# A change to a kernel

A Trainium2 kernel in raw Bass. Each change is traced through the code before it is run; then its result is given, and at the end why.

## The inputs

From the reference program:

~~~python
kernel_name = 'mk_flamingo_gated_d2_seqx_r8_0dd4af'
~~~

The reference program's inputs, by name, type and shape:

~~~text
x: float32 [16, 128, 128]
ctx_1024: float32 [16, 128, 128]
g_xattn: float32 [2]
g_ffn: float32 [2]
L0_xattn_Wk_w: float32 [128, 128]
L0_xattn_Wk_b: float32 [128]
L0_xattn_Wq_w: float32 [128, 128]
L0_xattn_Wq_b: float32 [128]
L0_xattn_Wv_w: float32 [128, 128]
L0_xattn_Wv_b: float32 [128]
L0_xattn_Wo_w: float32 [128, 128]
L0_xattn_Wo_b: float32 [128]
L0_ffn_gate_kernel: float32 [128, 8]
L0_ffn_w0_kernel: float32 [8, 128, 256]
L0_ffn_w1_kernel: float32 [8, 128, 256]
L0_ffn_wo_kernel: float32 [8, 256, 128]
L1_xattn_w_cq: float32 [128]
L1_xattn_b_cq: float32 []
L1_xattn_w_c: float32 [128]
L1_xattn_b_c: float32 []
L1_xattn_w_q: float32 [128]
L1_xattn_b_q: float32 []
L1_xattn_W_l: float32 [128, 512]
L1_xattn_b_l: float32 [128]
L1_ffn_w_gate: float32 [512, 128]
L1_ffn_w_up: float32 [512, 128]
L1_ffn_w_down: float32 [128, 512]
~~~

## The kernel

This version passes the check below. Parts that the changes do not touch are left out, as marked.

~~~python
from contextlib import ExitStack
import concourse.bass as bass
from concourse import mybir
ALU = mybir.AluOpType
ACT = mybir.ActivationFunctionType
AX = mybir.AxisListType
F32 = mybir.dt.float32
F32R = mybir.dt.float32r
BF16 = mybir.dt.bfloat16
U32 = mybir.dt.uint32
P = 128
BATCH = 16
PAIRS = BATCH // 2
TOK = 2 * P
HEADS = 16
DH = P // HEADS
HALF = P // 2
EXPERTS = 8
# ... lines 19 to 24 stand in the diff
NI = INNER // P
EPS = 1e-5
# ... lines 27 to 57 stand in the diff
    "dve.m_h": (265, 276, 289, 313, 325, 335, 345, 362, 363), "dve.logits": 272, "dve.top2": 280,
    "dve.weights": 292, "dve.weights_sum": 295, "dve.y": (299, 314, 323, 330, 339, 357, 364, 367),
    "dve.f_max": 393, "dve.f_ainv": 400, "dve.f_max_max": 409, "dve.f_q2c": 428, "dve.x3": 440,
    "dve.g_amax": 455, "dve.g_clamp": 459, "dve.g_scales": 462, "dve.g_q": 470, "dve.g_u": (477, 484, 499, 517),
# ... lines 62 to 67 stand in the diff
        self.c = c
# ... lines 69 to 76 stand in the diff
        return slice(self.c, self.c + 1)
def order(engine):
    steps = []
    for step, at in AT.items():
# ... lines 81 to 87 stand in the diff
    if value > 0:
        eng.wait_ge(sem, value)
def build(nc, A, out):
    ctx = ExitStack()
    with ctx:
        def sb(name, shape, dt=F32):
            return ctx.enter_context(nc.sbuf_tensor(name, shape, dt))
        def bank(name, shape=(P, 512)):
            return ctx.enter_context(nc.psum_tensor(name, list(shape), F32))
        def sem(name):
            return ctx.enter_context(nc.semaphore(name))
        wqkv_raw = sb("wqkv_raw", [P, 3, P])
        wqkv_hi = sb("wqkv_hi", [P, 3, P], F32R)
        wqkv_lo = sb("wqkv_lo", [P, 3, P], F32R)
        bqk = sb("bqk", [P, 2])
        bv_row = sb("bv_row", [1, P])
        wo_t = sb("wo_t", [P, P])
        bo_row = sb("bo_row", [1, P])
        gains = sb("gains", [P, 4])
        th = sb("th", [P, 4])
        th_half = sb("th_half", [P, 1])
        w01_raw = sb("w01_raw", [P, 2, TILES * P])
        w01_hi = sb("w01_hi", [P, 2, TILES * P], F32R)
        w01_lo = sb("w01_lo", [P, 2, TILES * P], F32R)
        wdn = sb("wdn", [P, TILES, P])
        gate_raw = sb("gate_raw", [P, EXPERTS])
        gate_hi = sb("gate_hi", [P, EXPERTS], F32R)
        gate_lo = sb("gate_lo", [P, EXPERTS], F32R)
        wcq = sb("wcq", [P, 3])
        bsum3 = sb("bsum3", [P, 3])
        bsum = sb("bsum", [P, 1])
        wl = sb("wl", [P, 4, P])
        bl_all = sb("bl_all", [P, P])
        wf_raw = sb("wf_raw", [P, 3, INNER])
        wf_r = sb("wf_r", [P, 3, INNER])
        wf_t = sb("wf_t", [P, 3, INNER])
        wf_q = sb("wf_q", [P, 3, INNER], BF16)
        wabs = sb("wabs", [P, 3])
        wmean = sb("wmean", [P, 3])
        wscale = sb("wscale", [P, 3])
        cg = sb("cg", [P, 3])
        ident = sb("ident", [P, P])
        ident_bf = sb("ident_bf", [P, P], BF16)
        ones = sb("ones", [P, P])
# ... lines 132 to 136 left out
        expert_no = sb("expert_no", [P, EXPERTS])
# ... lines 138 to 145 stand in the diff
        a_xn = sb("a_xn", [P, 2, P])
        a_xhi = sb("a_xhi", [P, TOK], F32R)
        a_xlo = sb("a_xlo", [P, TOK], F32R)
        qk_parts = sb("qk_parts", [P, 2, 3, TOK], BF16)
        qk_rest = sb("qk_rest", [P, 2, TOK])
        k_rows = sb("k_rows", [P, HEADS // 2, TOK], BF16)
        q_rows = sb("q_rows", [P, HEADS // 2, TOK], BF16)
        v_diag = sb("v_diag", [P, 2, HEADS // 4, 4 * VSTEP])
# ... lines 154 to 160 stand in the diff
        m_st = sb("m_st", [P, 2, 6])
# ... lines 162 to 232 left out
        ps_d = bank("ps_d")
# ... lines 234 to 240 stand in the diff
        parts_out = [sem("k_parts_out"), sem("q_parts_out")]
        rows_in = [sem("k_rows_in"), sem("q_rows_in")]
        stored = sem("stored")
# ... lines 244 to 250 stand in the diff
        s_cthi = sem("s_cthi"); s_ctlo = sem("s_ctlo")
        s_proj = [sem("s_k"), sem("s_q")]
        s_p1 = [sem("s_k1"), sem("s_q1")]
        s_rest = [sem("s_krest"), sem("s_qrest")]
        s_p2 = [sem("s_k2"), sem("s_q2")]
# ... lines 256 to 262 stand in the diff
        s_gate = sem("s_gate"); s_log = sem("s_log"); s_top = sem("s_top"); s_topi = sem("s_topi")
# ... lines 264 to 290 left out
                wait(eng, s_mh, q.count(len(DVE_TILES), DVE_TILES.index(k) + 1))
# ... lines 292 to 321 stand in the diff
                    wait(sp, s_ctlo, q.count(1, 1))
# ... lines 323 to 354 stand in the diff
                if p := due(now, "sp.load_f"):
                    wait(sp, s_fq, p.before().count(1, 1))
                    sp.dma_start(ctx_in[:], c_d[p.rows()].rearrange("o s b d -> s (o b) d")).then_inc(ld_f, 16)
# ... lines 358 to 364 left out
        def _(pool):
# ... lines 366 to 381 left out
            def rstd(p, s_mv, s_rs, mv, rs):
                pool.wait_ge(s_mv, p.count(2, 2))
                pool.tensor_tensor(rs[:, 0], mv[:, :, 1], eps_col[:], ALU.add).then_inc(s_rs, 1)
                pool.tensor_tensor(rs[:, 1], mv[:, :, 0], minus_ones[:], ALU.mult).then_inc(s_rs, 1)
                pool.wait_ge(s_rs, p.count(4, 1))
                pool.tensor_tensor(rs[:, 2], rs[:, 0], minus_half[:], ALU.pow).then_inc(s_rs, 1)
# ... lines 388 to 397 stand in the diff
                    if p := due(now, "pool.part3", n):
# ... lines 399 to 408 stand in the diff
                        pool.wait_ge(s_z1, p.count(len(POOL_TILES), n + 1))
                        wait(pool, s_dn, p.count(EXPERTS, k // TPE - 1))
                        pool.tensor_tensor(m_h[:, k % 4], m_u[:, k % 2], m_z1[:, n % 2],
                                           ALU.mult).then_inc(s_mhp, 1)
# ... lines 413 to 438 left out
                if p := due(now, "pool.f_prod"):
                    pool.wait_ge(s_fc2, p.count(1, 1))
                    wait(pool, s_fz, p.before().count(1, 1))
                    pool.tensor_tensor(f_prod[:], f_ct[:], f_c2q[:], ALU.mult).then_inc(s_fpr, 1)
# ... lines 443 to 448 stand in the diff
                                           ALU.mult).then_inc(s_attn, 1)
        @block.scalar
        def _(act):
            act.preload_act_table(ACT.Exp)
# ... lines 453 to 478 stand in the diff
# ... lines 479 to 498 left out
# ... lines 499 to 512 stand in the diff
                        wait(act, s_mu, p.count(TILES, k - 1))
# ... lines 514 to 544 left out
                if p := due(now, "act.top_exp"):
                    act.wait_ge(s_tdf, p.count(1, 1))
                    wait(act, s_tp, p.before().count(5, 5))
# ... lines 548 to 553 stand in the diff
                    act.activation(f_ctq[:], ps_f[:, 0:TOK], ACT.Identity, scale=wcq[:, 0:1],
                                   bias=wcq[:, 1:2]).then_inc(s_fcq, 1)
# ... lines 556 to 582 left out
                if p := due(now, "act.f_c2q"):
# ... lines 584 to 586 left out
# ... lines 587 to 592 stand in the diff
# ... lines 593 to 624 left out
        def _(pe):
            def split_product(dst, hi_w, lo_w, hi_x, lo_x, start=True):
                pe.matmul(dst, hi_w, hi_x, start=start, stop=False)
                pe.matmul(dst, lo_w, hi_x, start=False, stop=False)
                return pe.matmul(dst, hi_w, lo_x, start=False, stop=True)
# ... lines 630 to 636 left out
            for now in order("pe"):
                for u in range(4):
                    if p := due(now, "pe.scores", u):
# ... lines 640 to 646 stand in the diff
                                r = slice(hq * HALF, hq * HALF + 6 * DH)
                                last = pe.matmul(ps_sc[:, hq, hp * HALF:(hp + 1) * HALF],
# ... lines 649 to 652 left out
                if p := due(now, "pe.m_xt"):
                    wait(pe, s_y, p.before().count(2 * EXPERTS, 2 * EXPERTS))
                    pe.wait_ge(s_mxn, p.count(2, 2))
                    for b in range(2):
                        last = pe.transpose(ps_d[:, b * P:(b + 1) * P], m_xn[:, b], ident[:])
                    last.then_inc(s_mxt, 1)
# ... lines 659 to 666 stand in the diff
                                             m_xlo[:, s], gate_hi[:], gate_lo[:])
                    last.then_inc(s_gate, 1)
                if p := due(now, "pe.a_xt"):
                    if p.first:
# ... lines 671 to 677 stand in the diff
                if p := due(now, "pe.kq", 0):
# ... lines 679 to 694 stand in the diff
                    if p.first:
                        pe.wait_ge(w_out, 80)
# ... lines 697 to 703 stand in the diff
# ... lines 704 to 747 left out
                if p := due(now, "pe.g_qt"):
                    pe.wait_ge(s_gq, p.count(1, 1))
                    wait(pe, s_o, p.before().count(2, 2))
                    for b in range(2):
                        last = pe.transpose(ps_g[:, b * HALF:(b + 1) * HALF].bitcast(BF16), g_q[:, b], ident_bf[:])
                    last.then_inc(s_gqt, 1)
                for u in range(4):
# ... lines 755 to 760 stand in the diff
                                             wf_q[:, n, c0:c0 + 256], start=True, stop=True)
                        last.then_inc(s_gu, 1)
# ... lines 763 to 793 left out
                for n in range(EXPERTS):
                    if p := due(now, "pe.down", n):
# ... lines 796 to 802 left out
                        for b in range(2):
                            for k in range(TPE):
                                m = TPE * n + k
                                last = pe.matmul(ps_d[:, b * P:(b + 1) * P], m_h[:, m % 4, b * P:(b + 1) * P],
                                                 wdn[:, m], start=(k == 0), stop=(k == TPE - 1))
                        last.then_inc(s_dn, 1)
                for k in range(TILES):
# ... lines 810 to 815 stand in the diff
# ... lines 816 to 819 left out
                        for n in range(2):
                            w = slice(k * P, (k + 1) * P)
                            last = split_product(ps_z[k % 2][:, n * TOK:(n + 1) * TOK], w01_hi[:, n, w],
                                                 w01_lo[:, n, w], m_xhi[:], m_xlo[:])
# ... lines 824 to 866 stand in the diff
                    dve.bn_stats(st[:, b], x[:, b]).then_inc(s_st, 1)
                for b in range(2):
# ... lines 869 to 874 stand in the diff
# ... lines 875 to 883 left out
                for u in range(4):
# ... lines 885 to 890 left out
                    if p := due(now, "dve.head_shift", u):
                        sc = ps_sc[:].rearrange("p a (h k) -> p (a h) k", k=HALF)
                        dve.wait_ge(s_hmax, p.count(4, u + 1))
                        wait(dve, s_exp, p.count(4, u - 1))
# ... lines 895 to 911 stand in the diff
                                      ALU.subtract).then_inc(s_mxlo, 1)
# ... lines 913 to 965 left out
                if p := due(now, "dve.weights_sum"):
                    dve.wait_ge(s_w12, p.count(4, 4))
                    wait(dve, s_y, p.before().count(2 * EXPERTS, 2 * EXPERTS))
                    dve.tensor_tensor(weights[:], w_first[:], w_second[:], ALU.add).then_inc(s_w, 1)
                for b in range(2):
# ... lines 971 to 976 stand in the diff
                if p := due(now, "dve.a_xlo"):
# ... lines 978 to 980 left out
                for n in range(2):
                    if p := due(now, "dve.part_rest", n):
                        dve.wait_ge(s_p1[n], p.count(1, 1))
# ... lines 984 to 991 stand in the diff
                    dve.tensor_reduce(f_nmax[:], ps_f[:, 0:TOK].rearrange("p (b q) -> p b q", b=2), AX.X, ALU.max,
# ... lines 993 to 1080 left out
    half = HEADS // 2
# ... lines 1082 to 1106 left out
~~~

## The check

Each version is built for the chip and then run in the instruction-level simulator with its race detector on. The run must end, and the outputs must be finite and agree with the reference within bounds. A version can fail by a data race, a semaphore race, a deadlock, NaN or inf, wrong values, a read of memory that it has not written, or a refusal by the build. The simulator fills memory that was never written with NaN and refuses most reads of bytes that still belong to an earlier tile.

## Change 1, to the kernel above

~~~diff
--- before.py
+++ after.py
@@ -19,6 +19,8 @@
 HID = 256
 TILES = EXPERTS * HID // P
 TPE = HID // P
+HALF_W = TILES * P // 2
+SUM_DVE = {0: (1, 3)}
 POOL_TILES = (1, 3, 5, 7, 9, 11, 13)
 DVE_TILES = tuple(k for k in range(TILES) if k not in POOL_TILES)
 INNER = 512
@@ -27,31 +29,32 @@
 ROUND = 1.5 * 2.0 ** 23
 QUAD = P // 4
 VSTEP = QUAD + DH
+PART_SLOTS = ((slice(0, 3), slice(3, 5), slice(5, 6)), (slice(1, 6, 2), slice(0, 5, 4), slice(2, 3)))
 SLOTS = 112
 AT = {
-    "sp.load_a": 0, "sp.store_parts": (27, 31), "sp.fetch_rows": (45, 106), "sp.load_res": 124,
+    "sp.load_a": 0, "sp.store_parts": (25, 26, 27, 29, 30, 31), "sp.fetch_rows": (45, 106), "sp.load_res": 124,
     "sp.load_f": 355, "sp.store": 553,
-    "pool.a_rstd": 30, "pool.ct_lo": 45, "pool.part3": (65, 68),
-    "pool.head_norm": (147, 178, 217, 224),
+    "pool.a_rstd": 30, "pool.ct_lo": 20, "pool.part3": (65, 68),
+    "pool.head_sum": (124, 168, 195, 208), "pool.head_norm": (147, 178, 217, 224),
     "pool.m_rstd": 255, "pool.m_h": (283, 293, 317, 327, 331, 345, 351), "pool.top_probs": 291,
     "pool.y_res": 380, "pool.f_rstd": 391, "pool.f_prod": 434,
     "pool.g_rstd": 453,
-    "act.a_norm": 31, "act.ct_hi": 40, "act.a_xhi": 44,
-    "act.part1": (47, 69), "act.part2": (53, 71), "act.head_exp": (114, 125, 168, 193), "act.v_diag": 146,
+    "act.a_norm": 31, "act.ct_hi": 12, "act.a_xhi": 44,
+    "act.part1": (34, 69), "act.part2": (42, 71), "act.head_exp": (114, 125, 168, 193), "act.v_diag": 138,
     "act.o_t": (202, 229), "act.m_norm": 259, "act.m_xhi": 262,
     "act.m_tanh": (267, 269, 272, 289, 294, 299, 310, 322, 327, 328, 330, 331, 335, 339, 352, 354),
     "act.top_exp": 292, "act.f_norm": 382, "act.f_ct": 390,
     "act.f_exp": 408, "act.f_an": 410, "act.f_at": 415, "act.f_exp_max": 424, "act.f_c2q": 429, "act.f_w4": 437,
     "act.g_norm": 449, "act.g_r": 458, "act.g_qt": 467,
     "act.g_tanh": (473, 487, 497, 521), "act.g_pr": (524, 540), "act.g_pq": (528, 544), "act.g_pt": (539, 547),
-    "pe.a_xt": 14, "pe.kq": (25, 37), "pe.scores": (90, 105, 124, 150), "pe.v": 121,
+    "pe.a_xt": 26, "pe.kq": (10, 37), "pe.scores": (90, 105, 124, 150), "pe.v": 121,
     "pe.weighted_v": (159, 167, 212, 218), "pe.out": (177, 221), "pe.m_xt": 237,
     "pe.up": (241, 242, 250, 260, 264, 269, 273, 280, 301, 306, 309, 312, 317, 322, 334, 335), "pe.gate": 243,
     "pe.down": (265, 283, 303, 308, 313, 332, 340, 346), "pe.f_ct": 365, "pe.f_scores": 375, "pe.f_at": 390,
     "pe.f_c2q": 396, "pe.f_z": 419, "pe.g_qt": 448, "pe.g_up": (456, 463, 475, 490), "pe.g_pt": (505, 526),
     "pe.g_down": (509, 529),
     "dve.a_stats": 4, "dve.m_stats": 246, "dve.f_stats": 369, "dve.g_stats": 441,
-    "dve.a_xlo": 40, "dve.part_rest": (49, 60), "dve.head_max": (116, 125, 144, 173),
+    "dve.a_xlo": 50, "dve.part_rest": (36, 60), "dve.head_max": (116, 125, 144, 173),
     "dve.head_shift": (118, 127, 147, 179), "dve.head_sum": (134, 166, 208, 216), "dve.head_inv": (135, 167, 209, 217), "dve.x1": (214, 244),
     "dve.m_xlo": 258,
     "dve.m_u": (263, 270, 274, 283, 286, 294, 312, 317, 322, 327, 332, 336, 341, 352, 360, 361),
@@ -62,6 +65,13 @@
     "dve.g_p": (478, 493, 501, 520), "dve.g_pmax": (495, 527), "dve.g_pclamp": (506, 528),
     "dve.g_pscales": (511, 533), "dve.out": (539, 542),
 }
+ONCE = {
+    "sp.w_moe": 3, "sp.w_out": 4, "sp.w_fin": 46, "sp.w_ffn": 47, "sp.w_late": 107,
+    "act.qkv_hi": 1, "act.w_hi": (60, 61, 62, 63), "act.gate_hi": 64, "act.th": 65,
+    "pool.w_lo": (69, 70), "pe.w_total": 38,
+    "dve.qkv_scale": 1, "dve.qkv_lo": 2, "dve.w_lo": (61, 62), "dve.gate_lo": 63, "dve.w_small": 64, "dve.w_abs": 65,
+    "dve.w_scale": 66, "dve.w_round": (67, 68, 69), "dve.w_clip": (70, 71),
+}
 START = tuple(SLOTS * c for c in range(PAIRS))
 class Pair:
     def __init__(self, c):
@@ -69,8 +79,8 @@
         self.first = c == 0
     def count(self, per_pair, k):
         return self.c * per_pair + k
-    def before(self):
-        return Pair(self.c - 1)
+    def before(self, n=1):
+        return Pair(self.c - n)
     def after(self):
         return Pair(self.c + 1) if self.c + 1 < PAIRS else None
     def rows(self):
@@ -81,7 +91,14 @@
         if step.startswith(engine + "."):
             for n, offset in enumerate(at if isinstance(at, tuple) else (at,)):
                 steps += [(START[c] + offset, step, n, c) for c in range(PAIRS)]
+    for step, at in ONCE.items():
+        if step.startswith(engine + "."):
+            for n, offset in enumerate(at if isinstance(at, tuple) else (at,)):
+                steps.append((offset, step, n, 0))
     return [(step, n, c) for _, step, n, c in sorted(steps)]
+def sums(c, u, dve):
+    before = [(a, b) for a in range(PAIRS) for b in range(4) if (a, b) < (c, u) and (b in SUM_DVE.get(a, ())) == dve]
+    return len(before) + 1
 def due(now, step, n=0):
     return Pair(now[2]) if now[0] == step and now[1] == n else None
 def wait(eng, sem, value):
@@ -138,8 +155,8 @@
         x_in = sb("x_in", [P, 2, P])
         x_res = sb("x_res", [P, 2, P])
         ct_in = sb("ct_in", [P, TOK])
-        ct_hi = sb("ct_hi", [P, TOK], F32R)
-        ct_lo = sb("ct_lo", [P, TOK], F32R)
+        ct_hi = sb("ct_hi", [P, 2, TOK], F32R)
+        ct_lo = sb("ct_lo", [P, 2, TOK], F32R)
         a_st = sb("a_st", [P, 2, 6])
         a_mv = sb("a_mv", [P, 2, 2])
         a_rs = sb("a_rs", [P, 4, 2])
@@ -154,7 +171,7 @@
         head_max = sb("head_max", [P, 2, HALF])
         shifted = sb("shifted", [P, 2, HEADS, HALF])
         attn = sb("attn", [P, 2, HEADS, P])
-        head_sum = sb("head_sum", [P, 2, HALF])
+        tree = sb("tree", [P, 2, 15, HALF])
         head_inv = sb("head_inv", [P, 2, HALF])
         o_t = sb("o_t", [P, 2, P])
         x1 = sb("x1", [P, 2, P])
@@ -234,7 +251,7 @@
         ps_a = bank("ps_a")
         ps_f = bank("ps_f")
         ps_g = bank("ps_g")
-        parts_dram = nc.dram_tensor("parts_dram", (2, PAIRS, P, 3, TOK), BF16, kind="Internal").ap()
+        rows_dram = nc.dram_tensor("rows_dram", (2, PAIRS, 6, P, TOK), BF16, kind="Internal").ap()
         w_attn = sem("w_attn"); w_out = sem("w_out"); w_moe = sem("w_moe"); w_late = sem("w_late")
         w_fin = sem("w_fin"); w_ffn = sem("w_ffn")
         ld_a = sem("ld_a"); ld_res = sem("ld_res"); ld_f = sem("ld_f")
@@ -244,7 +261,7 @@
         c_id = sem("c_id"); c_misc = sem("c_misc"); c_th = sem("c_th"); c_thh = sem("c_thh")
         c_zero = sem("c_zero")
         c_wq = sem("c_wq"); c_hi = sem("c_hi"); c_lo = sem("c_lo"); c_thbo = sem("c_thbo")
-        c_mhi = sem("c_mhi"); c_mlo = sem("c_mlo"); c_mlo1 = sem("c_mlo1"); c_bs = sem("c_bs")
+        c_hi0 = sem("c_hi0"); c_hi1 = sem("c_hi1"); c_ghi = sem("c_ghi"); c_glo = sem("c_glo"); c_mlo = sem("c_mlo"); c_mlo1 = sem("c_mlo1"); c_bs = sem("c_bs")
         c_abs = sem("c_abs"); c_tot = sem("c_tot"); c_wm = sem("c_wm"); c_wr = sem("c_wr")
         s_ast = sem("s_ast"); s_amv = sem("s_amv"); s_ars = sem("s_ars"); s_axn = sem("s_axn")
         s_axt = sem("s_axt"); s_axhi = sem("s_axhi"); s_axlo = sem("s_axlo")
@@ -256,7 +273,7 @@
         s_p3 = [sem("s_k3"), sem("s_q3")]
         s_v = sem("s_v"); s_vd = sem("s_vd")
         s_score = sem("s_score"); s_hmax = sem("s_hmax"); s_shift = sem("s_shift"); s_exp = sem("s_exp")
-        s_hsum = sem("s_hsum"); s_hinv = sem("s_hinv"); s_attn = sem("s_attn")
+        s_tree = sem("s_tree"); s_hsum = sem("s_hsum"); s_hinv = sem("s_hinv"); s_attn = sem("s_attn")
         s_pv = sem("s_pv"); s_ot = sem("s_ot"); s_res = sem("s_res"); s_x1 = sem("s_x1")
         s_mst = sem("s_mst"); s_mmv = sem("s_mmv"); s_mrs = sem("s_mrs"); s_mxn = sem("s_mxn")
         s_mxt = sem("s_mxt"); s_mxhi = sem("s_mxhi"); s_mxlo = sem("s_mxlo")
@@ -292,30 +309,35 @@
         block = ctx.enter_context(nc.Block())
         @block.sync
         def _(sp):
-            def last_weights():
-                sp.dma_start(wdn[:], A["wdn"].rearrange("n (t p) e -> p (n t) e", p=P)).then_inc(w_late, 16)
-                sp.dma_start(wl[:], A["wl"].rearrange("(k d) o -> d k o", d=P)).then_inc(w_late, 16)
-            def later_weights():
-                sp.dma_start(w01_raw[:, 0].rearrange("e (n h) -> e n h", n=EXPERTS),
-                             A["w0"].rearrange("n e h -> e n h")).then_inc(w_moe, 16)
-                sp.dma_start(w01_raw[:, 1].rearrange("e (n h) -> e n h", n=EXPERTS),
-                              A["w1"].rearrange("n e h -> e n h")).then_inc(w_moe, 16)
-                sp.dma_start(gate_raw[:], A["gate"]).then_inc(w_moe, 16)
-                sp.dma_start(gains[:, 0:2], A["g_xattn"].partition_broadcast(P)).then_inc(w_out, 16)
-                sp.dma_start(gains[:, 2:4], A["g_ffn"].partition_broadcast(P)).then_inc(w_out, 16)
-                sp.dma_start(bo_row[:], A["bo"].partition_broadcast(1)).then_inc(w_out, 16)
-                sp.dma_start(bv_row[:], A["bv"].partition_broadcast(1)).then_inc(w_out, 16)
-                sp.dma_start(wo_t[:], A["wo"]).then_inc(w_out, 16)
-                for i, src in enumerate(("w_cq", "w_q", "w_c")):
-                    sp.dma_start(wcq[:, i:i + 1], A[src]).then_inc(w_fin, 16)
-                for i, src in enumerate(("b_cq", "b_q", "b_c")):
-                    sp.dma_start(bsum3[:, i:i + 1], A[src].partition_broadcast(P)).then_inc(w_fin, 16)
-                sp.dma_start(bl_all[:], A["bl"].partition_broadcast(P)).then_inc(w_fin, 16)
-                sp.dma_start(wf_raw[:, 0], A["wg"]).then_inc(w_ffn, 16)
-                sp.dma_start(wf_raw[:, 1], A["wu"]).then_inc(w_ffn, 16)
-                sp.dma_start(wf_raw[:, 2].rearrange("p (k o) -> p k o", k=NI),
-                              A["wd"].rearrange("(k p) o -> p k o", p=P)).then_inc(w_ffn, 16)
             for now in order("sp"):
+                if due(now, "sp.w_moe"):
+                    sp.wait_ge(w_attn, 80)
+                    sp.wait_ge(ld_a, 32)
+                    sp.dma_start(w01_raw[:, 0].rearrange("e (n h) -> e n h", n=EXPERTS),
+                                 A["w0"].rearrange("n e h -> e n h")).then_inc(w_moe, 16)
+                    sp.dma_start(w01_raw[:, 1].rearrange("e (n h) -> e n h", n=EXPERTS),
+                                 A["w1"].rearrange("n e h -> e n h")).then_inc(w_moe, 16)
+                    sp.dma_start(gate_raw[:], A["gate"]).then_inc(w_moe, 16)
+                if due(now, "sp.w_out"):
+                    sp.dma_start(gains[:, 0:2], A["g_xattn"].partition_broadcast(P)).then_inc(w_out, 16)
+                    sp.dma_start(gains[:, 2:4], A["g_ffn"].partition_broadcast(P)).then_inc(w_out, 16)
+                    sp.dma_start(bo_row[:], A["bo"].partition_broadcast(1)).then_inc(w_out, 16)
+                    sp.dma_start(bv_row[:], A["bv"].partition_broadcast(1)).then_inc(w_out, 16)
+                    sp.dma_start(wo_t[:], A["wo"]).then_inc(w_out, 16)
+                if due(now, "sp.w_fin"):
+                    for i, src in enumerate(("w_cq", "w_q", "w_c")):
+                        sp.dma_start(wcq[:, i:i + 1], A[src]).then_inc(w_fin, 16)
+                    for i, src in enumerate(("b_cq", "b_q", "b_c")):
+                        sp.dma_start(bsum3[:, i:i + 1], A[src].partition_broadcast(P)).then_inc(w_fin, 16)
+                    sp.dma_start(bl_all[:], A["bl"].partition_broadcast(P)).then_inc(w_fin, 16)
+                if due(now, "sp.w_ffn"):
+                    sp.dma_start(wf_raw[:, 0], A["wg"]).then_inc(w_ffn, 16)
+                    sp.dma_start(wf_raw[:, 1], A["wu"]).then_inc(w_ffn, 16)
+                    sp.dma_start(wf_raw[:, 2].rearrange("p (k o) -> p k o", k=NI),
+                                 A["wd"].rearrange("(k p) o -> p k o", p=P)).then_inc(w_ffn, 16)
+                if due(now, "sp.w_late"):
+                    sp.dma_start(wdn[:], A["wdn"].rearrange("n (t p) e -> p (n t) e", p=P)).then_inc(w_late, 16)
+                    sp.dma_start(wl[:], A["wl"].rearrange("(k d) o -> d k o", d=P)).then_inc(w_late, 16)
                 if p := due(now, "sp.load_a"):
                     q = p.before()
                     wait(sp, s_axn, q.count(2, 2))
@@ -323,32 +345,22 @@
                     sp.dma_start(x_in[:], x_d[p.rows()].rearrange("o s b d -> s (o b) d")).then_inc(ld_a, 16)
                     sp.dma_start(ct_in[:].rearrange("d (b s) -> d b s", b=2),
                                  ct_d[p.rows()].rearrange("o d b s -> d (o b) s")).then_inc(ld_a, 16)
-                    if p.first:
-                        sp.wait_ge(w_attn, 80)
-                        later_weights()
                 for n in range(2):
-                    if p := due(now, "sp.store_parts", n):
-                        sp.wait_ge(s_p3[n], p.count(1, 1))
-                        sp.dma_start(parts_dram[n][p.rows()].rearrange("o c r t -> c (o r) t"),
-                                     qk_parts[:, n]).then_inc(parts_out[n], 16)
+                    for r, done in enumerate((s_p1[n], s_p2[n], s_p3[n])):
+                        if p := due(now, "sp.store_parts", 3 * n + r):
+                            sp.wait_ge(done, p.count(1, 1))
+                            at = PART_SLOTS[n][r]
+                            dst = rows_dram[n, p.c, at].rearrange("s c t -> c s t")
+                            src = qk_parts[:, n, r].unsqueeze(1).to_broadcast([P, dst.shape[1], TOK])
+                            sp.dma_start(dst, src).then_inc(parts_out[n], 16)
                 for n, rows in enumerate((k_rows, q_rows)):
                     if p := due(now, "sp.fetch_rows", n):
-                        sp.wait_ge(parts_out[n], p.count(16, 16))
+                        sp.wait_ge(parts_out[n], p.count(48, 48))
                         wait(sp, s_score, p.before().count(4, 4))
-                        at = 0
-                        for a, reps in enumerate((3, 2, 1)):
-                            for hq in range(2):
-                                lo = hq * HALF + at * DH
-                                parts = slice(a, a + 1) if n == 0 else slice(0, reps)
-                                src = parts_dram[n][p.rows(), hq * HALF:(hq + 1) * HALF, parts, :]
-                                src = src.rearrange("o (j h) r t -> (o r) j h t", h=HEADS // 2)
-                                if n == 0 and reps > 1:
-                                    src = src.to_broadcast([reps, DH, HEADS // 2, TOK])
-                                sp.dma_start(rows[lo:lo + reps * DH, :, :],
-                                             src).then_inc(rows_in[n], 16)
-                            at += reps
-                        if p.first and n == 1:
-                            last_weights()
+                        for hq in range(2):
+                            src = rows_dram[n, p.c, :, hq * HALF:(hq + 1) * HALF]
+                            sp.dma_start(rows[hq * HALF:hq * HALF + 6 * DH],
+                                         src.rearrange("s (j h) t -> j s h t", h=HEADS // 2)).then_inc(rows_in[n], 16)
                 if p := due(now, "sp.load_res"):
                     wait(sp, s_x1, p.before().count(2, 2))
                     sp.dma_start(x_res[:], x_d[p.rows()].rearrange("o s b d -> s (o b) d")).then_inc(ld_res, 16)
@@ -388,10 +400,17 @@
                 pool.wait_ge(s_rs, p.count(4, 3))
                 pool.tensor_tensor(rs[:, 3], rs[:, 2], rs[:, 1], ALU.mult).then_inc(s_rs, 1)
             for now in order("pool"):
+                for n in range(2):
+                    if due(now, "pool.w_lo", n):
+                        half = slice(n * HALF_W, (n + 1) * HALF_W)
+                        pool.wait_ge(c_hi1, n + 1)
+                        pool.tensor_tensor(w01_lo[:, 1, half], w01_raw[:, 1, half], w01_hi[:, 1, half].bitcast(F32),
+                                           ALU.subtract).then_inc(c_mlo1, 1)
                 if p := due(now, "pool.ct_lo"):
                     pool.wait_ge(s_cthi, p.count(1, 1))
-                    wait(pool, s_v, p.before().count(1, 1))
-                    pool.tensor_tensor(ct_lo[:], ct_in[:], ct_hi[:].bitcast(F32), ALU.subtract).then_inc(s_ctlo, 1)
+                    wait(pool, s_v, p.before(2).count(1, 1))
+                    pool.tensor_tensor(ct_lo[:, p.c % 2], ct_in[:], ct_hi[:, p.c % 2].bitcast(F32),
+                                       ALU.subtract).then_inc(s_ctlo, 1)
                 if p := due(now, "pool.a_rstd"):
                     rstd(p, s_amv, s_ars, a_mv, a_rs)
                 for n in range(2):
@@ -399,10 +418,6 @@
                         pool.wait_ge(s_p2[n], p.count(1, 1))
                         pool.tensor_tensor(qk_parts[:, n, 2], qk_rest[:, n], qk_parts[:, n, 1],
                                            ALU.subtract).then_inc(s_p3[n], 1)
-                        if p.first and n == 1:
-                            pool.wait_ge(c_mhi, 2)
-                            pool.tensor_tensor(w01_lo[:, 1], w01_raw[:, 1], w01_hi[:, 1].bitcast(F32),
-                                               ALU.subtract).then_inc(c_mlo1, 1)
                 for n, k in enumerate(POOL_TILES):
                     if p := due(now, "pool.m_h", n):
                         pool.wait_ge(s_mu, p.count(TILES, k + 1))
@@ -443,6 +458,18 @@
                 for u in range(4):
                     b, k0 = u // 2, HALF * (u % 2)
                     e = attn[:, b, :, k0:k0 + HALF]
+                    if (p := due(now, "pool.head_sum", u)) and u not in SUM_DVE.get(p.c, ()):
+                        pool.wait_ge(s_exp, p.count(4, u + 1))
+                        wait(pool, s_hinv, p.count(4, u - 1))
+                        src, at, n = e, 0, HEADS // 2
+                        lvl = 0
+                        while n:
+                            lvl += 1
+                            dst = tree[:, u % 2, at:at + n, :]
+                            pool.tensor_tensor(dst, src[:, 0:n, :], src[:, n:2 * n, :], ALU.add).then_inc(s_tree, 1)
+                            if n > 1:
+                                pool.wait_ge(s_tree, 4 * sums(p.c, u, False) - 4 + lvl)
+                            src, at, n = dst, at + n, n // 2
                     if p := due(now, "pool.head_norm", u):
                         pool.wait_ge(s_hinv, p.count(4, u + 1))
                         pool.tensor_tensor(e, e, head_inv[:, u % 2].unsqueeze(1).to_broadcast([P, HEADS, HALF]),
@@ -453,26 +480,31 @@
             for src, dst in (("wk", wqkv_raw[:, 1]), ("wq", wqkv_raw[:, 0]), ("wv", wqkv_raw[:, 2]),
                              ("bk", bqk[:, 1:2]), ("bq", bqk[:, 0:1])):
                 act.dma_start(dst, A[src]).then_inc(w_attn, 16)
-            def first_weights():
-                act.wait_ge(w_moe, 48)
-                for n in range(2):
-                    act.activation(w01_hi[:, n], w01_raw[:, n], ACT.Copy).then_inc(c_mhi, 1)
-                act.activation(gate_hi[:], gate_raw[:], ACT.Copy).then_inc(c_mhi, 1)
-                act.wait_ge(w_out, 80)
-                act.activation(th[:], gains[:], ACT.Tanh).then_inc(c_th, 1)
             for now in order("act"):
+                if due(now, "act.qkv_hi"):
+                    act.wait_ge(c_wq, 1)
+                    act.wait_ge(w_attn, 80)
+                    act.activation(wqkv_hi[:], wqkv_raw[:], ACT.Copy).then_inc(c_hi, 1)
+                for k in range(4):
+                    if due(now, "act.w_hi", k):
+                        n, half = k % 2, slice((k // 2) * HALF_W, (k // 2 + 1) * HALF_W)
+                        act.wait_ge(w_moe, 48)
+                        act.activation(w01_hi[:, n, half], w01_raw[:, n, half],
+                                       ACT.Copy).then_inc(c_hi1 if n else c_hi0, 1)
+                if due(now, "act.gate_hi"):
+                    act.wait_ge(w_moe, 48)
+                    act.activation(gate_hi[:], gate_raw[:], ACT.Copy).then_inc(c_ghi, 1)
+                if due(now, "act.th"):
+                    act.wait_ge(w_out, 80)
+                    act.activation(th[:], gains[:], ACT.Tanh).then_inc(c_th, 1)
                 if p := due(now, "act.ct_hi"):
                     act.wait_ge(ld_a, p.count(32, 32))
-                    wait(act, s_v, p.before().count(1, 1))
-                    act.activation(ct_hi[:], ct_in[:], ACT.Copy).then_inc(s_cthi, 1)
+                    wait(act, s_v, p.before(2).count(1, 1))
+                    act.activation(ct_hi[:, p.c % 2], ct_in[:], ACT.Copy).then_inc(s_cthi, 1)
                 if p := due(now, "act.a_xhi"):
                     act.wait_ge(s_axt, p.count(1, 1))
                     act.activation(a_xhi[:], ps_a[:, 0:TOK], ACT.Copy).then_inc(s_axhi, 1)
                 if p := due(now, "act.a_norm"):
-                    if p.first:
-                        act.wait_ge(c_wq, 1)
-                        act.wait_ge(w_attn, 80)
-                        act.activation(wqkv_hi[:], wqkv_raw[:], ACT.Copy).then_inc(c_hi, 1)
                     wait(act, s_axt, p.before().count(1, 1))
                     act.wait_ge(s_ars, p.count(4, 4))
                     for b in range(2):
@@ -499,14 +531,12 @@
                 for n in range(2):
                     if p := due(now, "act.part1", n):
                         act.wait_ge(s_proj[n], p.count(1, 1))
-                        wait(act, parts_out[n], p.before().count(16, 16))
+                        wait(act, parts_out[n], p.before().count(48, 48))
                         act.activation(qk_parts[:, n, 0], ps_a[:, 0:TOK], ACT.Identity,
                                        bias=bqk[:, 1 - n:2 - n]).then_inc(s_p1[n], 1)
                     if p := due(now, "act.part2", n):
                         act.wait_ge(s_rest[n], p.count(1, 1))
                         act.activation(qk_parts[:, n, 1], qk_rest[:, n], ACT.Copy).then_inc(s_p2[n], 1)
-                        if p.first and n == 1:
-                            first_weights()
                 for k in range(TILES):
                     if p := due(now, "act.m_tanh", k):
                         act.wait_ge(s_z, p.count(TILES, k + 1))
@@ -548,6 +578,8 @@
                     act.activation(texp[:], tdiff[:], ACT.Exp).then_inc(s_texp, 1)
                 if p := due(now, "act.f_ct"):
                     act.wait_ge(s_fct, p.count(1, 1))
+                    if p.first:
+                        act.wait_ge(w_fin, 112)
                     wait(act, s_fz, p.before().count(1, 1))
                     act.activation(f_ct[:], ps_f[:, 0:TOK], ACT.Copy).then_inc(s_fcs, 1)
                     wait(act, s_fs, p.before().count(1, 1))
@@ -587,6 +619,8 @@
                     act.activation(f_c2q[:], ps_f[:, 0:TOK], ACT.Copy).then_inc(s_fc2, 1)
                 if p := due(now, "act.f_w4"):
                     act.wait_ge(s_fq2, p.count(1, 1))
+                    if p.first:
+                        act.wait_ge(w_late, 32)
                     wait(act, s_fz, p.before().count(1, 1))
                     for b in range(2):
                         act.activation(f_w4[:, b], wl[:, 3], ACT.Identity,
@@ -640,7 +674,7 @@
                         b, k0 = u // 2, HALF * (u % 2)
                         if u == 0:
                             for n in range(2):
-                                pe.wait_ge(rows_in[n], p.count(96, 96))
+                                pe.wait_ge(rows_in[n], p.count(32, 32))
                         wait(pe, s_shift, p.count(4, u))
                         for hp in range(HEADS // 2):
                             for hq in range(2):
@@ -659,8 +693,7 @@
                 if p := due(now, "pe.gate"):
                     pe.wait_ge(s_mxlo, p.count(1, 1))
                     if p.first:
-                        pe.wait_ge(c_mlo, 2)
-                        pe.wait_ge(c_mlo1, 1)
+                        pe.wait_ge(c_glo, 1)
                     for b in range(2):
                         s = slice(b * P, (b + 1) * P)
                         last = split_product(ps_d[:, b * EXPERTS:(b + 1) * EXPERTS], m_xhi[:, s],
@@ -671,7 +704,7 @@
                         pe.wait_ge(c_id, 2)
                         pe.wait_ge(c_misc, 8)
                     pe.wait_ge(s_axn, p.count(2, 2))
-                    wait(pe, s_vd, p.before().count(2, 2))
+                    pe.wait_ge(s_rest[0], p.count(1, 1))
                     for b in range(2):
                         last = pe.transpose(ps_a[:, b * P:(b + 1) * P], a_xn[:, b], ident[:])
                     last.then_inc(s_axt, 1)
@@ -679,16 +712,17 @@
                     if p.first:
                         pe.wait_ge(c_lo, 1)
                     pe.wait_ge(s_ctlo, p.count(1, 1))
-                    pe.wait_ge(s_axlo, p.count(1, 1))
-                    split_product(ps_a[:, 0:TOK], wqkv_hi[:, 1], wqkv_lo[:, 1], ct_hi[:], ct_lo[:]
+                    wait(pe, s_vd, p.before().count(2, 2))
+                    split_product(ps_a[:, 0:TOK], wqkv_hi[:, 1], wqkv_lo[:, 1], ct_hi[:, p.c % 2], ct_lo[:, p.c % 2]
                                   ).then_inc(s_proj[0], 1)
                 if p := due(now, "pe.kq", 1):
-                    pe.wait_ge(s_rest[0], p.count(1, 1))
+                    pe.wait_ge(s_axlo, p.count(1, 1))
                     split_product(ps_a[:, 0:TOK], wqkv_hi[:, 0], wqkv_lo[:, 0], a_xhi[:], a_xlo[:]
                                   ).then_inc(s_proj[1], 1)
-                    if p.first:
-                        pe.wait_ge(c_abs, 1)
-                        pe.matmul(ps_g[:, 0:3], ones[:], wabs[:], start=True, stop=True).then_inc(c_tot, 1)
+                if due(now, "pe.w_total"):
+                    pe.wait_ge(c_misc, 8)
+                    pe.wait_ge(c_abs, 1)
+                    pe.matmul(ps_g[:, 0:3], ones[:], wabs[:], start=True, stop=True).then_inc(c_tot, 1)
                 if p := due(now, "pe.v"):
                     pe.wait_ge(s_rest[1], p.count(1, 1))
                     wait(pe, s_x1, p.before().count(2, 2))
@@ -697,7 +731,7 @@
                     for b in range(2):
                         s = slice(b * P, (b + 1) * P)
                         pe.matmul(ps_a[:, s], ones[0:1], bv_row[:], start=True, stop=False)
-                        last = split_product(ps_a[:, s], ct_hi[:, s], ct_lo[:, s], wqkv_hi[:, 2], wqkv_lo[:, 2],
+                        last = split_product(ps_a[:, s], ct_hi[:, p.c % 2, s], ct_lo[:, p.c % 2, s], wqkv_hi[:, 2], wqkv_lo[:, 2],
                                              start=False)
                     last.then_inc(s_v, 1)
                 if p := due(now, "pe.f_ct"):
@@ -755,6 +789,8 @@
                     if p := due(now, "pe.g_up", u):
                         b, c0 = u // 2, 256 * (u % 2)
                         pe.wait_ge(s_gqs, p.count(1, 1))
+                        if p.first and u == 0:
+                            pe.wait_ge(c_wr, 5)
                         wait(pe, s_gp, p.count(4, u))
                         for n in range(2):
                             last = pe.matmul(ps_g[:, 256 * n:256 * (n + 1)], g_qt[:, b * P:(b + 1) * P],
@@ -810,6 +846,11 @@
                     if p := due(now, "pe.up", k):
                         if k == 0:
                             pe.wait_ge(s_mxlo, p.count(1, 1))
+                        if p.first and k in (0, TILES // 2):
+                            half = 1 if k else 0
+                            pe.wait_ge(c_hi0, half + 1)
+                            pe.wait_ge(c_mlo, half + 1)
+                            pe.wait_ge(c_mlo1, half + 1)
                         wait(pe, s_mu, p.count(TILES, k - 1))
                         r = (k - 2) % TILES
                         q = p.before() if k < 2 else p
@@ -824,43 +865,6 @@
                         last.then_inc(s_z, 1)
         @block.vector
         def _(dve):
-            inv = float(DH) ** -0.5
-            dve.wait_ge(w_attn, 80)
-            dve.tensor_scalar(wqkv_raw[:, 0], wqkv_raw[:, 0], inv, None, ALU.mult).then_inc(c_wq, 1)
-            dve.tensor_scalar(bqk[:, 0:1], bqk[:, 0:1], inv, None, ALU.mult).then_inc(c_wq, 1)
-            dve.wait_ge(c_hi, 1)
-            dve.tensor_tensor(wqkv_lo[:], wqkv_raw[:], wqkv_hi[:].bitcast(F32), ALU.subtract).then_inc(c_lo, 1)
-            def first_weights():
-                dve.wait_ge(c_mhi, 1)
-                dve.tensor_tensor(w01_lo[:, 0], w01_raw[:, 0], w01_hi[:, 0].bitcast(F32),
-                                  ALU.subtract).then_inc(c_mlo, 1)
-                dve.wait_ge(c_mhi, 3)
-                dve.tensor_tensor(gate_lo[:], gate_raw[:], gate_hi[:].bitcast(F32), ALU.subtract).then_inc(c_mlo, 1)
-                dve.wait_ge(c_th, 1)
-                dve.tensor_scalar(th_half[:], th[:, 2:3], 0.5, None, ALU.mult).then_inc(c_thh, 1)
-                dve.wait_ge(w_fin, 112)
-                dve.tensor_scalar(bl_all[:], bl_all[:], th[:, 1:2], None, ALU.mult).then_inc(c_thbo, 1)
-                dve.tensor_reduce(bsum[:], bsum3[:], AX.X, ALU.add).then_inc(c_bs, 1)
-                dve.wait_ge(w_ffn, 48)
-                dve.tensor_reduce(wabs[:], wf_raw[:], AX.X, ALU.add, apply_absolute_value=True).then_inc(c_abs, 1)
-                dve.wait_ge(c_tot, 1)
-                dve.tensor_scalar(wmean[:], ps_g[:, 0:3], 1.0 / (P * INNER), 1e-5, ALU.mult,
-                                  ALU.max).then_inc(c_wm, 1)
-                dve.wait_ge(c_wm, 1)
-                dve.reciprocal(wscale[:], wmean[:]).then_inc(c_wm, 1)
-                dve.tensor_scalar(cg[:, 0:1], wmean[:, 0:1], 0.5 / 127.0, None, ALU.mult).then_inc(c_wm, 1)
-                dve.tensor_scalar(cg[:, 2:3], wmean[:, 2:3], th[:, 3:4], 1.0 / 127.0, ALU.mult,
-                                  ALU.mult).then_inc(c_wm, 1)
-                dve.wait_ge(c_wm, 3)
-                dve.tensor_scalar(cg[:, 1:2], wmean[:, 1:2], cg[:, 0:1], 1.0 / 127.0, ALU.mult,
-                                  ALU.mult).then_inc(c_wm, 1)
-                for n in range(3):
-                    dve.tensor_scalar(wf_r[:, n], wf_raw[:, n], wscale[:, n:n + 1], ROUND, ALU.mult,
-                                      ALU.add).then_inc(c_wr, 1)
-                dve.wait_ge(c_wr, 3)
-                dve.tensor_scalar(wf_t[:], wf_r[:], ROUND, 1.0, ALU.subtract, ALU.min).then_inc(c_wr, 1)
-                dve.wait_ge(c_wr, 4)
-                dve.tensor_scalar(wf_q[:], wf_t[:], -1.0, None, ALU.max).then_inc(c_wr, 1)
             def stats(p, x, st, mv, s_st, s_mv, s_rs):
                 wait(dve, s_rs, p.before().count(4, 4))
                 for b in range(2):
@@ -869,6 +873,57 @@
                     dve.wait_ge(s_st, p.count(2, b + 1))
                     dve.bn_aggr(mv[:, b], st[:, b]).then_inc(s_mv, 1)
             for now in order("dve"):
+                if due(now, "dve.qkv_scale"):
+                    inv = float(DH) ** -0.5
+                    dve.wait_ge(w_attn, 80)
+                    dve.tensor_scalar(wqkv_raw[:, 0], wqkv_raw[:, 0], inv, None, ALU.mult).then_inc(c_wq, 1)
+                    dve.tensor_scalar(bqk[:, 0:1], bqk[:, 0:1], inv, None, ALU.mult).then_inc(c_wq, 1)
+                if due(now, "dve.qkv_lo"):
+                    dve.wait_ge(c_hi, 1)
+                    dve.tensor_tensor(wqkv_lo[:], wqkv_raw[:], wqkv_hi[:].bitcast(F32), ALU.subtract).then_inc(c_lo, 1)
+                for n in range(2):
+                    if due(now, "dve.w_lo", n):
+                        half = slice(n * HALF_W, (n + 1) * HALF_W)
+                        dve.wait_ge(c_hi0, n + 1)
+                        dve.tensor_tensor(w01_lo[:, 0, half], w01_raw[:, 0, half], w01_hi[:, 0, half].bitcast(F32),
+                                          ALU.subtract).then_inc(c_mlo, 1)
+                if due(now, "dve.gate_lo"):
+                    dve.wait_ge(c_ghi, 1)
+                    dve.tensor_tensor(gate_lo[:], gate_raw[:], gate_hi[:].bitcast(F32),
+                                      ALU.subtract).then_inc(c_glo, 1)
+                if due(now, "dve.w_small"):
+                    dve.wait_ge(c_th, 1)
+                    dve.tensor_scalar(th_half[:], th[:, 2:3], 0.5, None, ALU.mult).then_inc(c_thh, 1)
+                    dve.wait_ge(w_fin, 112)
+                    dve.tensor_scalar(bl_all[:], bl_all[:], th[:, 1:2], None, ALU.mult).then_inc(c_thbo, 1)
+                    dve.tensor_reduce(bsum[:], bsum3[:], AX.X, ALU.add).then_inc(c_bs, 1)
+                if due(now, "dve.w_abs"):
+                    dve.wait_ge(w_ffn, 48)
+                    dve.tensor_reduce(wabs[:], wf_raw[:], AX.X, ALU.add, apply_absolute_value=True).then_inc(c_abs, 1)
+                if due(now, "dve.w_scale"):
+                    dve.wait_ge(c_tot, 1)
+                    dve.tensor_scalar(wmean[:], ps_g[:, 0:3], 1.0 / (P * INNER), 1e-5, ALU.mult,
+                                      ALU.max).then_inc(c_wm, 1)
+                    dve.wait_ge(c_wm, 1)
+                    dve.reciprocal(wscale[:], wmean[:]).then_inc(c_wm, 1)
+                    dve.tensor_scalar(cg[:, 0:1], wmean[:, 0:1], 0.5 / 127.0, None, ALU.mult).then_inc(c_wm, 1)
+                    dve.wait_ge(c_th, 1)
+                    dve.tensor_scalar(cg[:, 2:3], wmean[:, 2:3], th[:, 3:4], 1.0 / 127.0, ALU.mult,
+                                      ALU.mult).then_inc(c_wm, 1)
+                    dve.wait_ge(c_wm, 3)
+                    dve.tensor_scalar(cg[:, 1:2], wmean[:, 1:2], cg[:, 0:1], 1.0 / 127.0, ALU.mult,
+                                      ALU.mult).then_inc(c_wm, 1)
+                for n in range(3):
+                    if due(now, "dve.w_round", n):
+                        dve.wait_ge(c_wm, 2)
+                        dve.tensor_scalar(wf_r[:, n], wf_raw[:, n], wscale[:, n:n + 1], ROUND, ALU.mult,
+                                          ALU.add).then_inc(c_wr, 1)
+                if due(now, "dve.w_clip", 0):
+                    dve.wait_ge(c_wr, 3)
+                    dve.tensor_scalar(wf_t[:], wf_r[:], ROUND, 1.0, ALU.subtract, ALU.min).then_inc(c_wr, 1)
+                if due(now, "dve.w_clip", 1):
+                    dve.wait_ge(c_wr, 4)
+                    dve.tensor_scalar(wf_q[:], wf_t[:], -1.0, None, ALU.max).then_inc(c_wr, 1)
                 if p := due(now, "dve.a_stats"):
                     dve.wait_ge(ld_a, p.count(32, 32))
                     stats(p, x_in, a_st, a_mv, s_ast, s_amv, s_ars)
@@ -895,17 +950,20 @@
                         dve.tensor_tensor(shifted[:, u % 2], sc,
                                           head_max[:, u % 2].unsqueeze(1).to_broadcast([P, HEADS, HALF]),
                                           ALU.subtract).then_inc(s_shift, 1)
-                    if p := due(now, "dve.head_sum", u):
+                    if (p := due(now, "dve.head_sum", u)) and u in SUM_DVE.get(p.c, ()):
                         b, k0 = u // 2, HALF * (u % 2)
                         dve.wait_ge(s_exp, p.count(4, u + 1))
                         wait(dve, s_hinv, p.count(4, u - 1))
                         e = attn[:, b, :, k0:k0 + HALF]
-                        dve.tensor_reduce(head_sum[:, u % 2], e.rearrange("p h k -> p k h"), AX.X,
+                        dve.tensor_reduce(tree[:, u % 2, 14], e.rearrange("p h k -> p k h"), AX.X,
                                           ALU.add).then_inc(s_hsum, 1)
                     if p := due(now, "dve.head_inv", u):
-                        dve.wait_ge(s_hsum, p.count(4, u + 1))
+                        if u in SUM_DVE.get(p.c, ()):
+                            dve.wait_ge(s_hsum, sums(p.c, u, True))
+                        else:
+                            dve.wait_ge(s_tree, 4 * sums(p.c, u, False))
                         wait(dve, s_attn, p.count(4, u - 1))
-                        dve.reciprocal(head_inv[:, u % 2], head_sum[:, u % 2]).then_inc(s_hinv, 1)
+                        dve.reciprocal(head_inv[:, u % 2], tree[:, u % 2, 14]).then_inc(s_hinv, 1)
                 if p := due(now, "dve.m_xlo"):
                     dve.wait_ge(s_mxhi, p.count(1, 1))
                     dve.tensor_tensor(m_xlo[:], ps_d[:, 0:TOK], m_xhi[:].bitcast(F32),
@@ -971,6 +1029,8 @@
                     if p := due(now, "dve.x1", b):
                         dve.wait_ge(s_res, p.count(2, b + 1))
                         dve.wait_ge(ld_res, p.count(16, 16))
+                        if p.first:
+                            dve.wait_ge(c_th, 1)
                         wait(dve, s_y, p.before().count(2 * EXPERTS, 2))
                         dve.scalar_tensor_tensor(x1[:, b], ps_a[:, 0:P], th[:, 0:1], x_res[:, b], ALU.mult,
                                                  ALU.add).then_inc(s_x1, 1)
@@ -984,8 +1044,6 @@
                         wait(dve, s_p3[n], p.before().count(1, 1))
                         dve.scalar_tensor_tensor(qk_rest[:, n], ps_a[:, 0:TOK], bqk[:, 1 - n:2 - n],
                                                  qk_parts[:, n, 0], ALU.add, ALU.subtract).then_inc(s_rest[n], 1)
-                        if p.first and n == 1:
-                            first_weights()
                 if p := due(now, "dve.f_max"):
                     dve.wait_ge(s_fs, p.count(1, 1))
                     wait(dve, s_fa, p.before().count(2, 2))
~~~

### Trace

1. Hunks in order.
 - Constants: `HALF_W` = 1024, `SUM_DVE` (units 1 and 3 of pair 0), `PART_SLOTS`.
 - `AT`: new slots; `pe.kq` 0 goes ahead of `pe.a_xt`; `store_parts` has six entries; `pool.head_sum` is new.
 - `ONCE`, `before(n)`, `order` and `sums`: weight preparation becomes scheduled steps.
 - Buffers: `ct_hi`/`ct_lo` gain two slots; `head_sum` becomes `tree` [P,2,15,64]; `parts_dram` becomes `rows_dram` (2,8,6,P,256).
 - Semaphores: `c_hi0`, `c_hi1`, `c_ghi`, `c_glo`, `s_tree` added; `c_mhi` gone.
 - sp: weight loads split; stores replicate into six slots; the fetch is two DMAs per side.
 - pool: `w_lo` halves, `ct_lo` slot, tree sum.
 - act: weight steps, `ct_hi` slot, count 48, `w_fin` and `w_late` waits.
 - pe: `rows_in` 32, gate on `c_glo`, reordered `ps_a` steps, `w_total`, `c_wr`, halved `up` waits.
 - dve: one-time work split, sums only for `SUM_DVE`, `c_th` wait in `x1`.

2. Replicated slots. The old K stack was k0,k0,k0,k1,k1,k2 and the old Q stack q0,q1,q2,q0,q1,q0. New K slots are 0-2, 3-4, 5: the same stack. New Q puts q0 in 1,3,5, q1 in 0,4 and q2 in 2: q1,q0,q2,q0,q1,q0. The pairs are k0q1, k0q0, k0q2, k1q0, k1q1, k2q0, the same six products. Stepped slices by Python's rule cover all six slots, so nothing in `rows_dram` is left unwritten.

3. Row order at the fetch. `"s (j h) t -> j s h t"` gives 8 x 6 x 8 x 256 into `rows[hq*64 : hq*64+48]`, 48 x 8 x 256. The partition is now 6j+s, where it was 8s+j. Do the matmuls notice? `r = slice(hq * HALF, hq * HALF + 6 * DH)` contracts all 48 rows, and K and Q use the same order, so the sum only changes order. The SBUF destination steps partitions in dim 0 alone, as the Trainium skill's SBUF page asks. The old fetch also paired a 4-D source with a 3-D destination of equal element count. The store's source has a zero step in a middle dimension; a source may repeat by the DMA page, and its destination names each element once.

4. DMA counts. Three stores of 16 make 48 per pair and side. `sp.wait_ge(parts_out[n], p.count(48, 48))` needs every increment issued so far, because pair c+1's stores (slot 137 on, in pair c's frame) come after the fetches at 45 and 106 on sp. A partial count cannot meet it, which is the hazard the DMA page describes for shared semaphores. `rows_in` takes 2 x 16 = 32 and pe waits for 32c+32. The next fetch waits for `s_score` of the pair before. `part1` waits for 48 of the pair before, so all three parts have left `qk_parts`; `part2` follows on act, and pool follows through `s_p2`.

5. Tree. n = 8,4,2,1 writes rows 0-7, 8-11, 12-13, 14: four increments. Pair 0: `sums(0,0,False)` = 1, waits 1,2,3, end 4; `sums(0,2,False)` = 2, waits 5,6,7, end 8. Pair 1 unit 0: sums = 3, waits 9-11, end 12. Pair 7 unit 3: 2 + 24 + 4 = 30 sums in all, end 120. dve has `s_hsum` 1 and 2 for units 1 and 3 of pair 0. `head_inv` reads row 14 in both cases.

6. Tree reuse. Unit u writes `tree[u%2]` after `s_hinv` count(4, u-1), which covers unit u-2; pair 1 unit 0 waits 3, which covers pair 0 unit 2. Does pool normalise `e` in place before it is summed? `head_norm` waits on `s_hinv`, and that reciprocal waited for the sum. Each level waits on `s_tree` before reading the previous level, so Pool cores are not relied on for order.

7. Two slots of ct. Pair c writes `c % 2` after `before(2).count(1,1)` = c-1, so `s_v` of pair c-2 is done; that was the last reader of the slot. For c = 0 and 1 the value is -1 and 0, hence no wait. `ct_in` is reloaded only after `s_ctlo`, and that subtraction followed `s_cthi`.

8. `ps_a` chain. v(c-1) at slot 9 of pair c's frame, kq 0(c) at 10. kq 0 waits `s_vd` of c-1, so v is drained; v had waited for `s_x1` of c-2. part1 reads, part_rest reads after `s_p1`, a_xt waits `s_rest[0]`. a_xhi reads, a_xlo follows, kq 1 waits `s_axlo`. The dropped `s_vd` wait in a_xt is covered by kq 0. `pe.out` keeps its slots after part_rest 1; its waits are left out, and the order there did not move.

9. Deadlock in the first pair. kq 0 (10) needs ct_lo (pool 20), which needs ct_hi (act 12), which needs the load. qkv_hi (act 1) needs qkv_scale (dve 1); qkv_lo (dve 2) needs qkv_hi. a_xt (26) needs part_rest 0 (dve 36), then part1 0 (act 34), then kq 0. a_norm (act 31) needs a_rstd (pool 30), which needs a_stats (dve 4). No cycle. act 60-65 need `w_moe` and `w_out`, issued at sp 3 and 4. sp 31 needs part3 1, part2 1 (act 71) and part_rest 1 (dve 60), none behind `w_fin`. `w_total` (pe 38) needs dve 65, which needs `w_ffn` at sp 47; sp 45 needs only parts. kq 1 is ahead of `w_total`, so sp gets there.

10. Deadlock in a middle pair, in pair c's frame. kq 0(c+1) at 122 waits v_diag (act 138) and ct_lo (pool 132). Does either need pe work past 122? Act before 138 has head_exp 1 (125), needing head_shift 1 (dve 127) and scores 1 (pe 105); o_t(c-1) 1 (117) needs weighted_v at pe 106, head_norm (pool 112), head_inv (dve 105) and head_sum (pool 96). Pool 124 needs head_exp 0, from scores at pe 90. `pe.down` 7 of c-2, also at 122, needs m_h 15 (dve 139); dve head_inv 0 (135) ahead of it needs pool 124, and x1 at 132 needs pe 109. a_xt(c+1) (138) needs part_rest 0 (dve 148), behind head_shift 2 (147), which needs scores 2 (pe 124). Every visible edge points to earlier pe work. Head_inv 1 (dve 167) needs pool head_sum 1 (168), behind head_norm 0 (147), which needs dve 135. Closed.

11. Moved weights. `up` 0 waits `c_hi0`, `c_mlo`, `c_mlo1` at 1; `up` 8 waits 2; 1024 columns are tiles 0-7. `w01_hi[:,1]` is covered because pool waited `c_hi1` before `c_mlo1`. `gate_hi` is covered by `c_ghi` ahead of `c_glo`. `wf_q` is covered by `c_wr` 5; `wscale` by `c_wm` 2, since increments run wmean 1, wscale 2. `x1` waits `c_th`, `f_w4` waits `w_late`, `f_ct` waits `w_fin`. `ps_g` is first rewritten by g_qt after `s_gq`, a later dve result than `w_scale`. Waits for `wdn`, `th_half` and `bl_all` are in omitted lines.

12. Legality and space. Pool's new adds are fp32 in SBUF, never PSUM. SBUF grows by 2 KiB for ct and 7680 - 512 bytes for the tree, about 9 KiB; the total cannot be formed.

13. Weighing: no fault follows from any printed line. The riskiest new access is kq 0 writing `ps_a` ahead of a_xt, closed by `wait(pe, s_vd, p.before().count(2, 2))` and `pe.wait_ge(s_rest[0], p.count(1, 1))`. The residual risk is in the omitted waits for moved weights. The forecast is a pass.

Verdict before the run: it passes the check (chance of passing: 82 in 100).

### Result

The version passed the check.

## Why change 1 passed

A near version deadlocked:

~~~text
DeadlockException: Deadlock detected!
simulate(): machine quiescent with 6 timeline(s) still parked — deadlock:
  Core 0: PE waits for ACT, ACT waits for PE.
  Core 0: PE is stuck at I-3698 (EventSemaphore, just before kernel.py:795): s_gqs (Sem227) is 0 and must be >= 1. ACT I-1640 (Activation, kernel.py:636) would add 1, but comes 7 instructions after I-1629, where ACT is stuck; 7 more instructions would add to it.
  Core 0: ACT is stuck at I-1629 (Activation, kernel.py:502): s_v (Sem153) is 3 and must be >= 4. PE I-3710 (Matmult, kernel.py:662) would add 1, but comes 11 instructions after I-3698, where PE is stuck; 4 more instructions would add to it.
[cut]
~~~

From that version to this one:

~~~diff
--- before.py
+++ after.py
@@ -80,6 +80,6 @@
     def count(self, per_pair, k):
         return self.c * per_pair + k
-    def before(self):
-        return Pair(self.c - 1)
+    def before(self, n=1):
+        return Pair(self.c - n)
     def after(self):
         return Pair(self.c + 1) if self.c + 1 < PAIRS else None
@@ -156,6 +156,6 @@
         x_res = sb("x_res", [P, 2, P])
         ct_in = sb("ct_in", [P, TOK])
-        ct_hi = sb("ct_hi", [P, TOK], F32R)
-        ct_lo = sb("ct_lo", [P, TOK], F32R)
+        ct_hi = sb("ct_hi", [P, 2, TOK], F32R)
+        ct_lo = sb("ct_lo", [P, 2, TOK], F32R)
         a_st = sb("a_st", [P, 2, 6])
         a_mv = sb("a_mv", [P, 2, 2])
@@ -409,6 +409,7 @@
                 if p := due(now, "pool.ct_lo"):
                     pool.wait_ge(s_cthi, p.count(1, 1))
-                    wait(pool, s_v, p.before().count(1, 1))
-                    pool.tensor_tensor(ct_lo[:], ct_in[:], ct_hi[:].bitcast(F32), ALU.subtract).then_inc(s_ctlo, 1)
+                    wait(pool, s_v, p.before(2).count(1, 1))
+                    pool.tensor_tensor(ct_lo[:, p.c % 2], ct_in[:], ct_hi[:, p.c % 2].bitcast(F32),
+                                       ALU.subtract).then_inc(s_ctlo, 1)
                 if p := due(now, "pool.a_rstd"):
                     rstd(p, s_amv, s_ars, a_mv, a_rs)
@@ -499,6 +500,6 @@
                 if p := due(now, "act.ct_hi"):
                     act.wait_ge(ld_a, p.count(32, 32))
-                    wait(act, s_v, p.before().count(1, 1))
-                    act.activation(ct_hi[:], ct_in[:], ACT.Copy).then_inc(s_cthi, 1)
+                    wait(act, s_v, p.before(2).count(1, 1))
+                    act.activation(ct_hi[:, p.c % 2], ct_in[:], ACT.Copy).then_inc(s_cthi, 1)
                 if p := due(now, "act.a_xhi"):
                     act.wait_ge(s_axt, p.count(1, 1))
@@ -713,5 +714,5 @@
                     pe.wait_ge(s_ctlo, p.count(1, 1))
                     wait(pe, s_vd, p.before().count(2, 2))
-                    split_product(ps_a[:, 0:TOK], wqkv_hi[:, 1], wqkv_lo[:, 1], ct_hi[:], ct_lo[:]
+                    split_product(ps_a[:, 0:TOK], wqkv_hi[:, 1], wqkv_lo[:, 1], ct_hi[:, p.c % 2], ct_lo[:, p.c % 2]
                                   ).then_inc(s_proj[0], 1)
                 if p := due(now, "pe.kq", 1):
@@ -731,5 +732,5 @@
                         s = slice(b * P, (b + 1) * P)
                         pe.matmul(ps_a[:, s], ones[0:1], bv_row[:], start=True, stop=False)
-                        last = split_product(ps_a[:, s], ct_hi[:, s], ct_lo[:, s], wqkv_hi[:, 2], wqkv_lo[:, 2],
+                        last = split_product(ps_a[:, s], ct_hi[:, p.c % 2, s], ct_lo[:, p.c % 2, s], wqkv_hi[:, 2], wqkv_lo[:, 2],
                                              start=False)
                     last.then_inc(s_v, 1)
~~~

The easiest break was act's `ct_hi` step, a data refresh scheduled among older pairs' work. In the near version one buffer served all pairs, so `wait(act, s_v, p.before().count(1, 1))` at pair 4 asked for 4, the V product of pair 3. That sits on PE at 336 + 121 = 457, while pair 0's `pe.g_up` 0 sits at 456 and waits for `s_gqs` 1. The add to `s_gqs` comes from ACT's `act.g_qt` at 467, behind pair 4's `act.ct_hi` at 448 + 12 = 460. The message shows exactly this: PE at I-3698 wants `s_gqs` 1, ACT at I-1629 wants `s_v` 4 and sees 3. The near diff's hunk header puts the `ct_hi` activation on line 502, the line the message names for I-1629, and of the printed PE steps only `g_up` waits on `s_gqs`.

The passing version asks for `p.before(2).count(1, 1)`, which is 3 at pair 4. Pair 2's V product stands at 345, far ahead of 456, so ACT goes on to `g_qt`. The shorter wait is sound because `ct_hi` and `ct_lo` have two slots and pair c uses `p.c % 2`: pair 3's V still reads slot 1 while pair 4 fills slot 0. The deciding rule comes from the code and the message: each engine's steps run in slot order, so a wait must not need work queued behind a step that waits on it.

On a chip. No chip run of this version is shown, and a pass in the simulator leaves that open.

The trace in hindsight. The forecast was right. Step 7 decided the memory side: it found the wait value c-1 and the last reader of the slot. The real risk was only partly closed: step 10 traced kq 0, `down` and `a_xt`, but never set act's `ct_hi` at 12 against PE's `g_up` four pairs older, and step 13 named `ps_a` as the riskiest access. The result settles the doubts on replicated slots, tree counts and moved weights for the simulator. The waits for `wdn`, `th_half`, `bl_all` and `pe.out`, and the space total, rested on left-out lines.

To carry over. When a step that refills a buffer is moved earlier in a multi-pair schedule, turn its reuse wait into absolute slots on both engines and look for an older pair's wait ahead of the needed step that itself needs a step behind the refill. If a second slot shortens that wait, check that every writer and reader uses the same slot index.
